# A change to a kernel

A Trainium2 kernel in raw Bass. Each change is traced through the code before it is run; then its result is given, and at the end why.

## The inputs

From the reference program:

~~~python
kernel_name = 'mk_macaron_d1_jaxref_r8_8a8c38'
~~~

The reference program's inputs, by name, type and shape:

~~~text
L0_attn_hidden_states: float32 [1, 1024, 512]
L0_attn_w_qkv: float32 [1536, 512]
L0_attn_q_ln_w: float32 [512]
L0_attn_q_ln_b: float32 [512]
L0_attn_k_ln_w: float32 [512]
L0_attn_k_ln_b: float32 [512]
L0_attn_w_out: float32 [512, 512]
L0_ffn_W_gate: float32 [1376, 512]
L0_ffn_W_up: float32 [1376, 512]
L0_ffn_W_down: float32 [512, 1376]
~~~

## The kernel

This version passes the check below. Parts that the changes do not touch are left out, as marked.

~~~python
from contextlib import ExitStack
import numpy as np
import concourse.bass as bass
from concourse import mybir
F32 = mybir.dt.float32
F32R = mybir.dt.float32r
BF16 = mybir.dt.bfloat16
ALU = mybir.AluOpType
ACT = mybir.ActivationFunctionType
AX_X = mybir.AxisListType.X
P = 128
S = 1024
D = 512
F = 1376
H = 32
HD = D // H
NT = S // P
DT = D // P
HALF = S // 2
HT = NT // 2
FT = -(-F // P)
QH = 4
NQ = H // QH
PARTS = 3
CLIP = 8.0
EPS = 1e-5
SCALE = HD ** -0.5
MASKED = -1e30
Q_RUNS = ((0, 3), (0, 2), (0, 1))
K_RUNS = ((0, 1), (0, 1), (0, 1), (1, 1), (1, 1), (2, 1))
N_PAIRS = 6
ROW_BIAS = N_PAIRS * HD
N_BIAS = 4 * PARTS
ROW_MAX = ROW_BIAS + N_BIAS
N_ROWS = ROW_MAX + PARTS
VC = HD + 1
VW = 32
SLOTS = 3
RING = 3
FFN_RAW = 3 * D
RAW_FFN = (0, 2 * FT)
PAIRS = (FT - 3) // 2
assert PAIRS == DT
LN_INSIDE = {(0, 0): 1, (0, 1): 2, (1, 0): 5}
MAX_CHUNKS = []
# ... lines 46 to 49 left out
KEY_GROUPS = [(b, kt, max(b * HALF, kt * P), kt // HT == b) for b in range(2) for kt in range((b + 1) * HT)]
NC = len(MAX_CHUNKS)
NG = len(KEY_GROUPS)
HALF_END = (HT - 1, NG - 1)
LAG = 6
def groups_of(s):
    return [p - LAG for p in range(NG) if (s > 0 or p >= LAG) and (s < NQ or p < LAG)]
def steps_of(s):
    uses = [[[] for _ in range(QH)] for _ in range(NG)]
    width = [(b + 1) * HALF - q0 for b, kt, q0, diag in KEY_GROUPS]
    work = [0.25 + (2 * width[p - LAG] + 3 * width[p - LAG - 1]) / HALF / 5 for p in range(NG)]
    if s < NQ - 1:
        chunks = [("max", (h, c)) for h in range(QH) for c in range(NC)]
        sizes = [0.2 + MAX_CHUNKS[c][2] / HALF for _, (h, c) in chunks]
        first = LAG if s == 0 else 0
        places, done, given = sum(work[first:]), 0, 0
        for p in range(first, NG):
            for h in range(QH):
                done += work[p] / QH
                while chunks and given + sizes[0] / 2 < done / places * sum_sizes(sizes, given):
                    uses[p][h].append(chunks.pop(0))
                    given += sizes.pop(0)
        uses[NG - 1][QH - 1] += chunks
    if 0 <= s < NQ:
        p = LAG if s == 0 else MAX_PLACE
        uses[p][0].insert(0, ("maxT", None))
    if s > 0:
        uses[OUT_PLACE[0]][1].append(("out", 0))
        uses[OUT_PLACE[1]][0].append(("out", 1))
    return uses
def sum_sizes(left, given):
    return sum(left) + given
OUT_PLACE = {1: LAG + 2, 0: (LAG + HT + 2) % NG}
MAX_PLACE = 1
def n_uses(s):
    return sum(len(uses) for place in steps_of(s) for uses in place)
def use_base(s):
    first = n_uses(-1)
    if isinstance(s, int) and s < 0:
        return 0
    if isinstance(s, int) and s == 0:
        return first
    if isinstance(s, int) and s == NQ:
        return use_base(NQ - 1) + n_uses(NQ - 1)
    return (s - 1) * n_uses(1) + (first + n_uses(0))
def macaron_block(nc, x_in, w_ffn, w_qkv, w_out, ln_w, ln_b, ident_in, ident_b_in, mask_in, bias_q, bias_k, out):
    ctx = ExitStack()
    with ctx:
        at = [-(-nc.sbuf_base // 64) * 64]
        def place(name, shape, dt, offset=None):
            size = int(np.prod(shape[1:])) * (2 if dt == BF16 else 4)
            if offset is None:
                offset, at[0] = at[0], -(-(at[0] + size) // 64) * 64
            return nc.alloc_sbuf_tensor_at(name, shape, dt, offset=offset)
        def region(size):
            start, at[0] = at[0], at[0] + size
            return start
        def sem(name):
            return ctx.enter_context(nc.semaphore(name))
        KB = 1024
        x_tok = place("x_tok", [P, NT, D], F32)
        xnT_at = region(32 * KB)
        xnT_hi = place("xnT_hi", [P, DT, S], F32R, xnT_at)
        xnT_lo = place("xnT_lo", [P, DT, S], F32R, xnT_at + 16 * KB)
        raw = place("raw", [P, 2, FFN_RAW], F32)
        xn = place("xn", [P, HT, D], F32)
        v_aug = place("v_aug", [P, NT, H * VC + HD], F32)
        ident = place("ident", [P, P], F32)
        ident_b = place("ident_b", [P, P], BF16)
        masks = place("masks", [P, 2, P], BF16)
        lnw = place("lnw", [P, 2, DT], F32)
        lnb = place("lnb", [P, 2, DT], F32)
        ln_stat = place("ln_stat", [P, 2, HT, 6], F32)
        ln_mv = place("ln_mv", [P, 2, HT, 2], F32)
        ln_var = place("ln_var", [P, 2, HT], F32)
        ln_rstd = place("ln_rstd", [P, 2, HT], F32)
        minus_half = place("minus_half", [P, HT], F32)
        qk_stat = place("qk_stat", [P, 2, 2, 6], F32)
        qk_mv = place("qk_mv", [P, 2, 2, 2], F32)
        qk_var = place("qk_var", [P, 2, 2], F32)
        qk_rstd = place("qk_rstd", [P, 2, 2], F32)
        A = region(40 * KB)
        gu_hi = place("gu_hi", [P, 2, 2, DT, P], F32R, A)
        gu_lo = place("gu_lo", [P, 2, 2, DT, P], F32R, A + 8 * KB)
        dn_hi = place("dn_hi", [P, 2, D], F32R, A + 16 * KB)
        dn_lo = place("dn_lo", [P, 2, D], F32R, A + 20 * KB)
        silu = place("silu", [P, 2, HALF], F32, A + 24 * KB)
        hid = place("hid", [P, 2, HALF], F32, A + 28 * KB)
        hid_hi = place("hid_hi", [P, 2, HALF], F32R, A + 32 * KB)
        hid_lo = place("hid_lo", [P, 2, HALF], F32R, A + 36 * KB)
        parts = place("parts", [P, 2, DT, 2, PARTS, 2 * P], BF16, A)
        attn = place("attn", [P, NT, D], F32, A)
        oT = place("oT", [P, 2, HALF], F32, A + 16 * KB)
        maxp = place("maxp", [P, QH, NC], F32, A + 20 * KB)
        maxv = place("maxv", [P, QH, NT], F32, A + 20 * KB + 512)
        maxr = place("maxr", [P, QH * NT], F32, A + 21 * KB)
        max_parts = place("max_parts", [P, PARTS, QH * NT], BF16, A + 21 * KB + 512)
        maxT = place("maxT", [PARTS * QH * NT, P], BF16, A + 22 * KB)
        rsum = place("rsum", [P, 2, HT, QH], F32, A + 23 * KB)
        wout_hi = place("wout_hi", [P, DT, D], F32R, A + 24 * KB)
        wout_lo = place("wout_lo", [P, DT, D], F32R, A + 32 * KB)
        B = region(72 * KB)
        wqk_hi = place("wqk_hi", [P, DT, 2 * D], F32R, B)
        wqk_lo = place("wqk_lo", [P, DT, 2 * D], F32R, B + 16 * KB)
        wv_hi = place("wv_hi", [P, DT, D], F32R, B + 32 * KB)
        wv_lo = place("wv_lo", [P, DT, D], F32R, B + 40 * KB)
        raw_qkv = place("raw_qkv", [P, DT, 3 * D], F32, B + 48 * KB)
        qk = place("qk", [P, 2, 2, D], F32, B + 48 * KB)
        qkT = place("qkT", [P, 2, 2, DT, P], F32, B + 56 * KB)
        qkT_rest = place("qkT_rest", [P, 2, 2, DT, P], F32, B + 64 * KB)
        rows = place("rows", [P, SLOTS, 2, QH, S], BF16, B)
        q_rows, k_rows = rows[:, :, 0], rows[:, :, 1]
        probs = place("probs", [P, 3, QH, HALF], F32, B + 48 * KB)
        v_quad = place("v_quad", [P, SLOTS, NT, QH * VC + HD], F32, xnT_at)
        aT_hi = place("aT_hi", [P, 2, DT, P], F32R, B)
        aT_lo = place("aT_lo", [P, 2, DT, P], F32R, B + 4 * KB)
        bank = [ctx.enter_context(nc.psum_tensor(f"bank{i}", [P, 512], F32)) for i in range(8)]
        gate_ps, up_ps, y_ps = bank[0:2], bank[2:4], bank[4:8]
        lnT_ps = {0: bank[0:4], 3: bank[4:6], 4: bank[0:4]}
        for l in LN_INSIDE.values():
            lnT_ps[l] = y_ps
        qk_ps, v_ps, qkT_ps = [bank[0:2], bank[2:4]], bank[4:6], bank[6:8]
        ring_a, ring_b, o_ps = bank[0:3], bank[3:6], bank[6:8]
        proj_ps, attnT_ps = bank[4:6], bank[6:8]
        qk_scr = nc.dram_tensor("qk_scr", (DT, 2, PARTS, P, S), BF16, kind="Internal").ap()
        max_scr = nc.dram_tensor("max_scr", (2, PARTS, QH * S), BF16, kind="Internal").ap()
        ident_loaded = sem("ident_loaded")
        const_in = sem("const_in")
        x_loaded = [sem(f"x_loaded{i}") for i in range(NT)]
        raw_in = [sem(f"raw_in{i}") for i in range(2)]
        raw_qkv_in = sem("raw_qkv_in")
# ... lines 181 to 185 left out
        wout_hi_done = sem("wout_hi_done")
        wout_lo_done = sem("wout_lo_done")
# ... lines 188 to 207 left out
        qk_done = sem("qk_done")
        v_done = sem("v_done")
        clipped = sem("clipped")
        v_clipped = sem("v_clipped")
# ... lines 212 to 214 left out
        qk_rs = sem("qk_rs")
        qk_normed = sem("qk_normed")
        qk_turned = sem("qk_turned")
        qkT_done = sem("qkT_done")
        part0_done = sem("part0_done")
        rest1_done = sem("rest1_done")
        part1_done = sem("part1_done")
        part2_done = sem("part2_done")
        parts_out = [sem(f"parts_out{i}") for i in range(2)]
        rows_in = [sem(f"rows_in{i}") for i in range(SLOTS)]
        v_in = [sem(f"v_in{i}") for i in range(SLOTS)]
        max_out = sem("max_out")
        max_in = [sem(f"max_in{i}") for i in range(SLOTS)]
        ring_a_done = sem("ring_a_done")
        ring_a_used = sem("ring_a_used")
        ring_b_done = sem("ring_b_done")
        probs_done = sem("probs_done")
        pv_done = sem("pv_done")
        oT_done = sem("oT_done")
# ... lines 234 to 240 left out
        out_sent = sem("out_sent")
        def atleast(eng, s, value):
            if not isinstance(value, int) or value > 0:
                eng.wait_ge(s, value)
        def wait_down(eng, half, k):
            if not isinstance(k, int) or k >= 2:
                eng.wait_ge(down_done, k + ((FT - 1) * half - 1))
            elif half and k == 0:
                eng.wait_ge(down_done, (FT - 1) * half)
            elif half:
                eng.wait_ge(y_done, HT * half)
        def wait_raw(eng, r0, k, parity):
            eng.wait_ge(raw_in[(r0 + parity) % 2], (k + (r0 - (r0 + parity) % 2 + 2)) * 8)
        def lnT_bank(l, t):
            return lnT_ps[l][t % len(lnT_ps[l])]
        last_use = use_base(NQ) + n_uses(NQ)
        def use_of(s, use):
            k = 0
            for place in steps_of(s if isinstance(s, int) else 1):
                for uses in place:
                    for this in uses:
                        k += 1
                        if this == use:
                            return use_base(s) + k
            raise ValueError(use)
        constants = ((ident_b, ident_b_in), (masks, mask_in), (lnw, ln_w), (lnb, ln_b))
        LN_BEHIND = NT - 1 - HT
        block = ctx.enter_context(nc.Block())
        @block.sync
        def _(sp):
            def load_x(t):
                sp.dma_start(x_tok[:, t, :], x_in[t * P:(t + 1) * P, :]).then_inc(x_loaded[t], 16)
            def load_raw(r, parity, src, width):
                atleast(sp, w_hi, 2 * r - 2)
                atleast(sp, w_lo, 2 * r - 2)
                sp.dma_start(raw[:, parity, 0:width], src).then_inc(raw_in[parity], 16)
            def load_first(n):
                load_raw(RAW_FFN[n], RAW_FFN[n] % 2, w_ffn[0], FFN_RAW)
            def load_ffn(n):
                for b in range(2):
# ... lines 281 to 286 left out
                    if n == 0 and b == 0:
                        sp.dma_start(raw_qkv[:, :, :], w_qkv).then_inc(raw_qkv_in, 16)
            for t in range(HT):
                load_x(t)
            sp.dma_start(ident[:, :], ident_in).then_inc(ident_loaded, 16)
            load_first(0)
            for t in range(HT, NT):
                load_x(t)
            for dst, src in constants:
                sp.dma_start(dst[tuple(slice(None) for _ in src.shape)], src).then_inc(const_in, 16)
            load_ffn(0)
            load_first(1)
            sp.wait_ge(ln_turned, HT * 4)
            sp.dma_start(xn[:, :, :], w_out).then_inc(raw_out_in, 16)
            for j in range(NT // 2):
                sp.wait_ge(part2_done, 2 * j + 2)
                sp.dma_start(qk_scr.rearrange("n c p r t -> r (n c p) t")[:, :, j * 2 * P:(j + 1) * 2 * P],
                             parts[:, j % 2].rearrange("r n c p t -> r (n c p) t")).then_inc(parts_out[j % 2], 16)
            for j in range(2):
                sp.wait_ge(parts_out[j], 16 * NT // 4)
            def load_rows(g):
                slot, n, heads = g % SLOTS, g * QH * HD // P, slice(g * QH % (P // HD), g * QH % (P // HD) + QH)
                for c, runs in ((0, Q_RUNS), (1, K_RUNS)):
                    row = 0
                    for part, length in runs:
                        src = qk_scr[n, c, part:part + length].rearrange("p (d h) t -> (p d) h t", d=HD)[:, heads, :]
                        sp.dma_start(rows[row:row + length * HD, slot, c, :, :], src).then_inc(rows_in[slot], 16)
                        row += length * HD
                sp.dma_start(rows[ROW_BIAS:ROW_MAX, slot, 0, :, :], bias_q[g]).then_inc(rows_in[slot], 16)
                sp.dma_start(rows[ROW_BIAS:N_ROWS, slot, 1, :, :], bias_k[g]).then_inc(rows_in[slot], 16)
            def load_v(g):
                sp.dma_start(v_quad[:, g % SLOTS, :, :],
                             v_aug[:, :, g * QH * VC:(g + 1) * QH * VC + HD]).then_inc(v_in[g % SLOTS], 16)
            def move_max(g):
                sp.wait_ge(ring_a_used, use_of(g, ("maxT", None)))
                if g >= 2:
                    sp.wait_ge(max_in[(g - 2) % SLOTS], 16 * ((g - 2) // SLOTS + 1))
                sp.dma_start(max_scr[g % 2].rearrange("p (r c) -> (p r) c", c=P), maxT[:, :]).then_inc(max_out, 16)
                sp.wait_ge(max_out, 16 * (g + 1))
                sp.dma_start(q_rows[ROW_MAX:N_ROWS, g % SLOTS, :, :],
                             max_scr[g % 2].rearrange("p (h t) -> p h t", h=QH)).then_inc(max_in[g % SLOTS], 16)
            load_rows(0)
            load_rows(1)
            sp.wait_ge(v_clipped, NT)
            for g in range(SLOTS - 1):
                load_v(g)
            for s in range(NQ):
                move_max(s)
                if s + 2 < NQ:
                    if s > 0:
                        sp.wait_ge(pv_done, NG * s)
                    load_rows(s + 2)
                    load_v(s + 2)
            load_ffn(1)
            for t in range(NT):
                sp.wait_ge(x_added, 2 * NT + t + 1)
                sp.dma_start(out[t * P:(t + 1) * P, :], x_tok[:, t, :]).then_inc(out_sent, 16)
            sp.wait_ge(out_sent, 16 * NT)
        @block.gpsimd
        def _(pool):
            pool.memset(minus_half[:, :], -0.5).then_inc(half_set, 1)
            pool.wait_ge(half_set, 1)
            def rsqrt(mv_ready, count, mv, var, rstd, eps_sem, rs_sem, done):
                pool.wait_ge(mv_ready, count)
                pool.tensor_scalar(var, mv, EPS, None, ALU.add).then_inc(eps_sem, 1)
                pool.wait_ge(eps_sem, done)
                pool.tensor_tensor(rstd, var, minus_half[:, 0:var.shape[1]], ALU.pow).then_inc(rs_sem, 1)
            def ln(l):
                b = l % 2
                for t in range(HT):
                    n = HT * l + t + 1
                    rsqrt(ln_mean, n, ln_mv[:, b, t, 1:2], ln_var[:, b, t:t + 1], ln_rstd[:, b, t:t + 1],
                          ln_eps, ln_rs, n)
            ln(0)
            pool.wait_ge(const_in, 16 * len(constants))
            for a in (lnw, lnb):
                pool.tensor_scalar(a[:, 0, :], a[:, 0, :], SCALE, None, ALU.mult).then_inc(q_scaled, 1)
            pool.memset(v_aug[:, :, :], 1.0).then_inc(v_ones, 1)
            for l in range(1, 4):
# ... lines 366 to 372 left out
        def _(pe):
            def three_pass(dst, a_hi, a_lo, b_hi, b_lo, start, stop):
                pe.matmul(dst, a_hi, b_hi, start=start, stop=False)
                pe.matmul(dst, a_hi, b_lo, start=False, stop=False)
                return pe.matmul(dst, a_lo, b_hi, start=False, stop=stop)
            def ln_turn(l, t):
                n, ps = HT * l + t, lnT_bank(l, t)
                pe.wait_ge(ln_normed, n + 1)
                if t >= len(lnT_ps[l]):
                    pe.wait_ge(ln_lo, n + 1 - len(lnT_ps[l]))
                for dt in range(DT):
                    ins = pe.transpose(ps[:, dt * P:(dt + 1) * P], xn[:, t, dt * P:(dt + 1) * P], ident[:, :])
                ins.then_inc(ln_turned, 1)
# ... lines 386 to 435 left out
            def project_qk(t):
# ... lines 437 to 441 left out
                else:
                    pe.wait_ge(ln_lo, HT * 3 + t - HT + 1)
                cols = slice(t * P, (t + 1) * P)
                for c in range(2):
                    atleast(pe, clipped, 2 * (t - 2) + c + 1)
                    for dt in range(DT):
                        w = slice(c * D, (c + 1) * D)
                        ins = three_pass(qk_ps[t % 2][c][:, :], xnT_hi[:, dt, cols], xnT_lo[:, dt, cols],
                                         wqk_hi[:, dt, w], wqk_lo[:, dt, w], dt == 0, dt == DT - 1)
                    ins.then_inc(qk_done, 1)
            def project_v(t):
                cols = slice(t * P, (t + 1) * P)
                atleast(pe, v_clipped, t - 1)
                for dt in range(DT):
                    ins = three_pass(v_ps[t % 2][:, :], xnT_hi[:, dt, cols], xnT_lo[:, dt, cols],
                                     wv_hi[:, dt, :], wv_lo[:, dt, :], dt == 0, dt == DT - 1)
                ins.then_inc(v_done, 1)
            def qk_turn(t):
                pe.wait_ge(qk_normed, t + 1)
                atleast(pe, qkT_done, t)
                for c in range(2):
                    for dt in range(DT):
                        ins = pe.transpose(qkT_ps[c][:, dt * P:(dt + 1) * P], qk[:, t % 2, c, dt * P:(dt + 1) * P],
                                           ident[:, :])
                ins.then_inc(qk_turned, 1)
            for t in range(NT):
                project_qk(t)
                if 0 < t <= HT // 2:
                    for c in range(2):
                        ln_turn(3, 2 * (t - 1) + c)
                if t == HT // 2 + 1:
                    pe.wait_ge(const_in, 16 * len(constants))
                if t > 0:
                    qk_turn(t - 1)
            for t in range(NT):
                if t == 2:
                    qk_turn(NT - 1)
                project_v(t)
            def ring_a_use(s, k, parity, use, slot, next_slot):
                kind, what = use
                ps = ring_a[(parity + k) % RING]
                atleast(pe, ring_a_used, use_base(s) + (k + 1 - RING))
                if kind == "max":
                    h, c = what
                    t, j, width, diag = MAX_CHUNKS[c]
                    ins = pe.matmul(ps[:, 0:width], q_rows[0:ROW_MAX, next_slot, h, t * P:(t + 1) * P],
                                    k_rows[0:ROW_MAX, next_slot, h, j * HALF:j * HALF + width],
                                    start=True, stop=diag is None)
                    if diag is not None:
                        ins = pe.matmul(ps[:, diag:diag + P], ident_b[:, :], masks[:, 0, :], start=False, stop=True)
                elif kind == "out":
                    b = what
                    pe.wait_ge(oT_done, s * 2 + (b - 1))
                    for t in range(HT):
                        ins = pe.transpose(ps[:, t * P:(t + 1) * P], oT[:, b, t * P:(t + 1) * P], ident[:, :])
                else:
                    pe.wait_ge(max_parts_done, s + 1)
                    ins = pe.transpose(ps[0:PARTS * QH * NT, 0:P // 2].bitcast(BF16),
                                       max_parts[:, :, :].rearrange("p a b -> p (a b)"), ident_b[:, :])
                ins.then_inc(ring_a_done, 1)
            def scores(s, u, h, slot):
                b, kt, q0, diag = KEY_GROUPS[u % NG]
                width = (b + 1) * HALF - q0
                ps = ring_b[(QH * u + h) % RING]
                atleast(pe, probs_done, s * (NG * QH) + (QH * u + h + 1 - RING))
                args = (ps[:, 0:width], k_rows[0:N_ROWS, slot, h, kt * P:(kt + 1) * P],
                        q_rows[0:N_ROWS, slot, h, q0:q0 + width])
                ins = pe.matmul(*args, start=True, stop=not diag)
                if diag:
                    ins = pe.matmul(ps[:, 0:P], ident_b[:, :], masks[:, 1, :], start=False, stop=True)
                ins.then_inc(ring_b_done, 1)
            def values(s, u, slot):
                b, kt, q0, diag = KEY_GROUPS[u % NG]
                pe.wait_ge(probs_done, s * (NG * QH) + QH * (u + 1))
                if kt == 0:
                    atleast(pe, oT_done, s * 2 + (b - 1 + 2 * (u // NG)))
                for h in range(QH):
                    ins = pe.matmul(o_ps[b][VW * h:VW * (h + 1), q0 - b * HALF:HALF],
                                    v_quad[:, slot, kt, h * VC:h * VC + VW], probs[:, u % 3, h, 0:(b + 1) * HALF - q0],
                                    start=kt == 0, stop=u % NG in HALF_END)
                ins.then_inc(pv_done, 1)
            def step(s, slot, parity, kind):
                next_slot = (slot + 1) % SLOTS
                if kind < NQ - 1:
                    rows_wait(s, next_slot, kind)
                k = 0
                for p, place in enumerate(steps_of(kind)):
                    u = p - LAG
                    active = kind >= 0 and u in groups_of(kind)
                    behind = kind > 0 and (active or u == 0) or active and u > 0
                    for h in range(QH):
                        for use in place[h]:
                            ring_a_use(s, k, parity, use, slot, next_slot)
                            k += 1
                        if h == QH - 1 and behind:
                            if u == 1 and kind < NQ:
                                v_wait(s, slot)
                            values(s, u - 1, (slot if u > 0 else slot - 1) % SLOTS)
                        if active:
                            if u == 0 and h == 0:
                                max_wait(s, slot)
                            scores(s, u, h, (slot if u >= 0 else slot - 1) % SLOTS)
            n_rows_dma = len(Q_RUNS) + len(K_RUNS) + 2
            def rows_wait(s, next_slot, kind):
                if isinstance(s, int):
                    pe.wait_ge(rows_in[next_slot], 16 * n_rows_dma * ((s + 1) // SLOTS + 1))
                else:
                    pe.wait_ge(rows_in[next_slot], loop_turn[0] * (16 * n_rows_dma) + 16 * n_rows_dma * loop_turn[1])
            def max_wait(s, slot):
                if isinstance(s, int):
                    pe.wait_ge(max_in[slot], 16 * (s // SLOTS + 1))
                else:
                    pe.wait_ge(max_in[slot], loop_turn[0] * 16 + 16 * loop_turn[2])
            def v_wait(s, slot):
                if isinstance(s, int):
                    pe.wait_ge(v_in[slot], 16 * (s // SLOTS + 1))
                else:
                    pe.wait_ge(v_in[slot], loop_turn[0] * 16 + 16 * loop_turn[2])
# ... lines 560 to 570 left out
            def attn_turn(t):
                pe.wait_ge(ring_a_used, last_use)
                atleast(pe, aT_lo_done, t - 1)
                for dt in range(DT):
                    ins = pe.transpose(attnT_ps[t % 2][:, dt * P:(dt + 1) * P], attn[:, t, dt * P:(dt + 1) * P],
                                       ident[:, :])
                ins.then_inc(attn_turned, 1)
            def out_project(t):
                pe.wait_ge(aT_lo_done, t + 1)
                atleast(pe, x_added, NT + t - 1)
                for dt in range(DT):
                    ins = three_pass(proj_ps[t % 2][:, :], aT_hi[:, t % 2, dt, :], aT_lo[:, t % 2, dt, :],
                                     wout_hi[:, dt, :], wout_lo[:, dt, :], dt == 0, dt == DT - 1)
                ins.then_inc(proj_done, 1)
            pe.wait_ge(wout_hi_done, 1)
            pe.wait_ge(wout_lo_done, 1)
            attn_turn(0)
            for t in range(NT):
# ... lines 589 to 596 left out
        def _(act):
            def ln_round(l, t):
                b, n = l % 2, HT * l + t
                cols = slice((b * HT + t) * P, (b * HT + t + 1) * P)
                act.wait_ge(ln_turned, n + 1)
                act.activation(xnT_hi[:, :, cols], lnT_bank(l, t)[:, :].rearrange("p (a b) -> p a b", b=P),
                               ACT.Copy).then_inc(ln_hi, 1)
            def hi_of(dst, src):
                act.activation(dst, src, ACT.Copy).then_inc(w_hi, 1)
            def ffn(n, b):
                r0, k0 = RAW_FFN[n] + b * FT, (2 * n + b) * FT
                def round_gate_up(k, parity):
                    slot, rs = (k0 + parity) % 2, (r0 + parity) % 2
                    wait_raw(act, r0, k, parity)
                    atleast(act, up_done, k + (k0 - 1))
                    hi_of(gu_hi[:, slot, :, :, :].rearrange("p a b c -> p (a b c)"), raw[:, rs, 0:2 * D])
                def round_down(k, parity):
                    slot, rs = (k0 + parity) % 2, (r0 + parity) % 2
                    wait_down(act, 2 * n + b, k)
                    hi_of(dn_hi[:, slot, :], raw[:, rs, 2 * D:])
                def step(k, parity, more=True):
                    slot = (k0 + parity) % 2
                    if more:
                        round_gate_up(k + 1, 1 - parity)
                    act.wait_ge(gate_done, k + (k0 + 1))
                    atleast(act, hid_done, k + (k0 - 1))
                    act.activation(silu[:, slot, :], gate_ps[slot][:, :], ACT.Silu).then_inc(silu_done, 1)
                    act.wait_ge(hid_done, k + (k0 + 1))
                    wait_down(act, 2 * n + b, k)
                    act.activation(hid_hi[:, slot, :], hid[:, slot, :], ACT.Copy).then_inc(hid_hi_done, 1)
                    if more:
                        round_down(k + 1, 1 - parity)
# ... lines 629 to 651 left out
            for t in range(NT):
# ... lines 653 to 664 left out
                if t % 2 == 0 and t >= 4:
                    act.wait_ge(parts_out[pair], 16)
                for c in range(2):
                    ins = act.activation(parts[:, pair, :, c, 0, cols], qkT[:, slot, c, :, :], ACT.Copy)
# ... lines 669 to 673 left out
            act.wait_ge(raw_out_in, 16)
            act.activation(wout_hi[:, :, :], xn[:, :, :], ACT.Copy).then_inc(wout_hi_done, 1)
            def read_outputs(s, b):
                act.wait_ge(pv_done, s * NG + (HALF_END[b] + 1))
                if not (isinstance(s, int) and s == 0):
                    act.wait_ge(ring_a_done, use_of(s, ("out", b)))
                act.activation(oT[:, b, :], o_ps[b][:, :], ACT.Copy).then_inc(oT_done, 1)
            def step(s, kind):
                for u in groups_of(kind):
                    b, kt, q0, diag = KEY_GROUPS[u % NG]
                    width = (b + 1) * HALF - q0
                    atleast(act, pv_done, s * NG + (u - 2))
                    for h in range(QH):
                        act.wait_ge(ring_b_done, s * (NG * QH) + (QH * u + h + 1))
                        act.activation(probs[:, u % 3, h, 0:width], ring_b[(QH * u + h) % RING][:, 0:width],
                                       ACT.Exp).then_inc(probs_done, 1)
                    if u == 0 and kind > 0:
                        read_outputs(s - 1, 1)
                    if u == HALF_END[0] + 1:
                        read_outputs(s, 0)
# ... lines 694 to 700 left out
            def attn_round(t):
                act.wait_ge(attn_turned, t + 1)
                atleast(act, proj_done, t - 1)
                act.activation(aT_hi[:, t % 2, :, :], attnT_ps[t % 2][:, :].rearrange("p (a b) -> p a b", b=P),
                               ACT.Copy).then_inc(aT_hi_done, 1)
# ... lines 706 to 714 left out
        def _(dve):
            def ln_stat_of(l, t):
                b = l % 2
                if l < 2:
                    dve.wait_ge(x_loaded[b * HT + t], 16)
                else:
                    dve.wait_ge(x_added, (l // 2 - 1) * NT + b * HT + t + 1)
                dve.bn_stats(ln_stat[:, b, t, :], x_tok[:, b * HT + t, :]).then_inc(ln_stats, 1)
                dve.wait_ge(ln_stats, HT * l + t + 1)
                dve.bn_aggr(ln_mv[:, b, t, :], ln_stat[:, b, t, :]).then_inc(ln_mean, 1)
            def ln_norm(l, t):
# ... lines 726 to 729 left out
                if l == 4:
                    dve.wait_ge(wout_lo_done, 1)
                dve.tensor_scalar(xn[:, t, :], x_tok[:, b * HT + t, :], ln_mv[:, b, t, 0:1],
                                  ln_rstd[:, b, t:t + 1], ALU.subtract, ALU.mult).then_inc(ln_normed, 1)
            def ln_rest(l, t):
                b, n = l % 2, HT * l + t
                cols = slice((b * HT + t) * P, (b * HT + t + 1) * P)
                dve.wait_ge(ln_hi, n + 1)
                dve.tensor_tensor(xnT_lo[:, :, cols], lnT_bank(l, t)[:, :].rearrange("p (a b) -> p a b", b=P),
                                  xnT_hi[:, :, cols].bitcast(F32), ALU.subtract).then_inc(ln_lo, 1)
            def each(f, l):
                for t in range(HT):
                    f(l, t)
            def lo_of(dst, src, hi):
                dve.tensor_tensor(dst, src, hi.bitcast(F32), ALU.subtract).then_inc(w_lo, 1)
            def ffn(n, b):
                r0, k0 = RAW_FFN[n] + b * FT, (2 * n + b) * FT
                def split_gate_up(k, parity):
                    slot, rs = (k0 + parity) % 2, (r0 + parity) % 2
                    wait_raw(dve, r0, k, parity)
                    dve.wait_ge(w_hi, k * 2 + (2 * r0 + 1))
                    atleast(dve, up_done, k + (k0 - 1))
                    lo_of(gu_lo[:, slot, :, :, :].rearrange("p a b c -> p (a b c)"), raw[:, rs, 0:2 * D],
                          gu_hi[:, slot, :, :, :].rearrange("p a b c -> p (a b c)"))
                def split_down(k, parity):
                    slot, rs = (k0 + parity) % 2, (r0 + parity) % 2
                    dve.wait_ge(w_hi, k * 2 + (2 * r0 + 2))
                    wait_down(dve, 2 * n + b, k)
                    lo_of(dn_lo[:, slot, :], raw[:, rs, 2 * D:], dn_hi[:, slot, :])
                def step(k, parity, more=True):
                    if more:
                        split_gate_up(k + 1, 1 - parity)
                    gated(k, parity)
                    if more:
                        split_down(k + 1, 1 - parity)
                def gated(k, parity):
# ... lines 766 to 775 left out
                    dve.tensor_tensor(hid_lo[:, slot, :], hid[:, slot, :], hid_hi[:, slot, :].bitcast(F32),
                                      ALU.subtract).then_inc(hid_lo_done, 1)
                if b == 0:
                    split_gate_up(0, 0)
# ... lines 780 to 794 left out
                with dve.Fori(0, PAIRS) as i:
                    step(i * 2 + 2, 0)
                    step(i * 2 + 3, 1)
                    if (n, b) == (0, 1):
                        for c, (lo, hi, cols) in enumerate(((wqk_lo, wqk_hi, slice(0, 2 * D)),
                                                            (wv_lo, wv_hi, slice(2 * D, 3 * D)))):
                            dve.wait_ge(wqkv_hi_done, i * 2 + (c + 1))
                            dve.tensor_tensor(lo[:, bass.ds(i, 1), :], raw_qkv[:, bass.ds(i, 1), cols],
                                              hi[:, bass.ds(i, 1), :].bitcast(F32),
                                              ALU.subtract).then_inc(wqkv_lo_done, 1)
                step(FT - 1, 0, more=b == 0)
            def add_y(n, b):
                for t in range(HT):
                    dve.wait_ge(y_done, HT * (2 * n + b) + t + 1)
                    dve.scalar_tensor_tensor(out=x_tok[:, b * HT + t, :], in0=y_ps[t][:, :], scalar=0.5,
                                             in1=x_tok[:, b * HT + t, :], op0=ALU.mult,
                                             op1=ALU.add).then_inc(x_added, 1)
# ... lines 812 to 819 left out
            def qk_clip(t):
                slot = t % 2
                for c in range(2):
                    dve.wait_ge(qk_done, 2 * t + c + 1)
                    atleast(dve, qk_turned, t - 1)
                    dve.tensor_scalar(qk[:, slot, c, :], qk_ps[slot][c][:, :], CLIP, -CLIP, ALU.min,
                                      ALU.max).then_inc(clipped, 1)
                for c in range(2):
                    dve.wait_ge(clipped, 2 * t + c + 1)
                    dve.bn_stats(qk_stat[:, slot, c, :], qk[:, slot, c, :]).then_inc(qk_stats, 1)
                for c in range(2):
                    dve.wait_ge(qk_stats, 2 * t + c + 1)
                    ins = dve.bn_aggr(qk_mv[:, slot, c, :], qk_stat[:, slot, c, :])
                ins.then_inc(qk_mean, 1)
            def qk_norm(t):
                slot = t % 2
                dve.wait_ge(qk_mean, t + 1)
                dve.wait_ge(qk_rs, t + 1)
                for c in range(2):
                    ins = dve.tensor_scalar(qk[:, slot, c, :], qk[:, slot, c, :], qk_mv[:, slot, c, 0:1],
                                            qk_rstd[:, slot, c:c + 1], ALU.subtract, ALU.mult)
                ins.then_inc(qk_normed, 1)
            def rest1(t):
                slot, pair, cols = t % 2, (t // 2) % 2, slice((t % 2) * P, (t % 2 + 1) * P)
                dve.wait_ge(part0_done, t + 1)
                atleast(dve, part2_done, t - 1)
                for c in range(2):
                    ins = dve.tensor_tensor(qkT_rest[:, slot, c, :, :], qkT[:, slot, c, :, :],
                                            parts[:, pair, :, c, 0, cols], ALU.subtract)
                ins.then_inc(rest1_done, 1)
            def rest2(t):
                slot, pair, cols = t % 2, (t // 2) % 2, slice((t % 2) * P, (t % 2 + 1) * P)
                dve.wait_ge(part1_done, t + 1)
                for c in range(2):
                    ins = dve.tensor_tensor(parts[:, pair, :, c, 2, cols], qkT_rest[:, slot, c, :, :],
                                            parts[:, pair, :, c, 1, cols], ALU.subtract)
                ins.then_inc(part2_done, 1)
            def v_clip(t):
                dve.wait_ge(v_done, t + 1)
                dve.tensor_scalar(v_aug[:, t, 0:H * VC].rearrange("p (h c) -> p h c", c=VC)[:, :, 0:HD],
                                  v_ps[t % 2][:, :].rearrange("p (h c) -> p h c", c=HD), CLIP, -CLIP, ALU.min,
                                  ALU.max).then_inc(v_clipped, 1)
            for t in range(NT):
                qk_clip(t)
                if t > 1:
                    rest2(t - 2)
                qk_norm(t)
                if t > 0:
                    rest1(t - 1)
                if t < HT // 2:
                    for c in range(2):
                        ln_rest(3, 2 * t + c)
            rest2(NT - 2)
            v_clip(0)
            rest1(NT - 1)
            v_clip(1)
            rest2(NT - 1)
            for t in range(2, NT):
                v_clip(t)
            dve.wait_ge(wout_hi_done, 1)
            dve.tensor_tensor(wout_lo[:, :, :], xn[:, :, :], wout_hi[:, :, :].bitcast(F32),
                              ALU.subtract).then_inc(wout_lo_done, 1)
            def ring_a_use(s, k, parity, use):
                kind, what = use
                ps = ring_a[(parity + k) % RING]
                dve.wait_ge(ring_a_done, use_base(s) + (k + 1))
                if kind == "max":
                    h, c = what
                    dve.reduce_max(maxp[:, h, c:c + 1], ps[:, 0:MAX_CHUNKS[c][2]], AX_X).then_inc(ring_a_used, 1)
                elif kind == "maxT":
                    atleast(dve, max_out, s * 16)
                    dve.tensor_copy(maxT[:, :], ps[0:PARTS * QH * NT, 0:P // 2].bitcast(BF16)).then_inc(ring_a_used, 1)
                else:
                    store_outputs(s - 1, what, ps)
            def split_max(s):
                n0 = s * 5
                dve.wait_ge(ring_a_used, use_base(s))
                dve.tensor_tensor(maxv[:, :, HT:NT], maxp[:, :, HT:NC:2], maxp[:, :, HT + 1:NC:2],
                                  ALU.max).then_inc(max_step, 1)
                dve.tensor_copy(maxv[:, :, 0:HT], maxp[:, :, 0:HT]).then_inc(max_step, 1)
                dve.wait_ge(max_step, n0 + 2)
                flat = maxv[:, :, :].rearrange("p h t -> p (h t)")
                dve.tensor_scalar(max_parts[:, 0, :], flat, -1.0, None, ALU.mult).then_inc(max_step, 1)
                dve.wait_ge(max_step, n0 + 3)
                dve.scalar_tensor_tensor(out=maxr[:, :], in0=flat, scalar=-1.0, in1=max_parts[:, 0, :], op0=ALU.mult,
                                         op1=ALU.subtract).then_inc(max_step, 1)
                dve.wait_ge(max_step, n0 + 4)
                dve.tensor_copy(max_parts[:, 1, :], maxr[:, :]).then_inc(max_step, 1)
                dve.wait_ge(max_step, n0 + 5)
                dve.tensor_tensor(max_parts[:, 2, :], maxr[:, :], max_parts[:, 1, :],
                                  ALU.subtract).then_inc(max_parts_done, 1)
            def store_outputs(s, b, ps):
                o = ps[:, :].rearrange("p (t h c) -> p t h c", t=HT, c=VW)
                dve.reciprocal(rsum[:, b, :, :], o[:, :, :, HD]).then_inc(rsum_done, 1)
                dve.wait_ge(rsum_done, s * 2 + (b + 1))
                if isinstance(s, int):
                    dst = attn[:, b * HT:(b + 1) * HT, s * QH * HD:(s + 1) * QH * HD]
                else:
                    dst = attn[:, b * HT:(b + 1) * HT, bass.ds(s * (QH * HD), QH * HD)]
                dve.tensor_tensor(dst.rearrange("p t (h c) -> p t h c", c=HD), o[:, :, :, 0:HD],
                                  rsum[:, b, :, :].unsqueeze(3).to_broadcast([P, HT, QH, HD]),
                                  ALU.mult).then_inc(ring_a_used, 1)
            def step(s, parity, kind):
                k = 0
                if 0 <= kind < NQ:
                    split_max(s)
                for place in steps_of(kind):
                    for uses in place:
                        for use in uses:
                            ring_a_use(s, k, parity, use)
                            k += 1
            parity0 = (n_uses(-1) + n_uses(0)) % RING
            step(-1, 0, -1)
            step(0, n_uses(-1) % RING, 0)
            with dve.Fori(0, (NQ - 2) // SLOTS) as i:
                for c in range(SLOTS):
                    step(i * SLOTS + (1 + c), parity0, 1)
            step(NQ - 1, parity0, NQ - 1)
            step(NQ, use_base(NQ) % RING, NQ)
            def attn_rest(t):
                dve.wait_ge(aT_hi_done, t + 1)
                dve.tensor_tensor(aT_lo[:, t % 2, :, :], attnT_ps[t % 2][:, :].rearrange("p (a b) -> p a b", b=P),
                                  aT_hi[:, t % 2, :, :].bitcast(F32), ALU.subtract).then_inc(aT_lo_done, 1)
            attn_rest(0)
            for t in range(NT):
# ... lines 945 to 957 left out
def _bf16_bits(a):
    return (np.ascontiguousarray(a, np.float32).view(np.uint32) >> 16).astype(np.uint16)
def _bf16_parts(a):
    rest, found = np.asarray(a, np.float32), []
    for _ in range(PARTS):
        part = (rest.view(np.uint32) & np.uint32(0xFFFF0000)).view(np.float32)
        found.append(part)
        rest = rest - part
    return found
# ... lines 967 to 979 left out
def _constants():
    eye = np.eye(P, dtype=np.float32)
    upper = np.triu(np.ones((P, P), np.float32), 1) * np.float32(MASKED)
    bias_q, bias_k = _bias_rows()
    return {"ident": eye, "ident_b": _bf16_bits(eye), "masks": _bf16_bits(np.stack([upper, upper.T], axis=1)),
            "bias_q": bias_q, "bias_k": bias_k}
def kernel(L0_attn_hidden_states, L0_attn_w_qkv, L0_attn_q_ln_w, L0_attn_q_ln_b, L0_attn_k_ln_w, L0_attn_k_ln_b,
# ... lines 987 to 1015 left out
    for name, a in arrays.items():
        arrays[name] = np.ascontiguousarray(a)
        ap = nc.dram_tensor(name, a.shape, mybir.dt.from_np(a.dtype), kind="ExternalInput").ap()
        args.append(ap.bitcast(BF16) if a.dtype == np.uint16 else ap)
    out = nc.dram_tensor("y", (S, D), F32, kind="ExternalOutput").ap()
    x, w_f, w_q, w_o, l_w, l_b, ident, ident_b, masks, bias_q, bias_k = args
# ... lines 1022 to 1025 left out
~~~

## The check

Each version is built for the chip and then run in the instruction-level simulator with its race detector on. The run must end, and the outputs must be finite and agree with the reference within bounds. A version can fail by a data race, a semaphore race, a deadlock, NaN or inf, wrong values, a read of memory that it has not written, or a refusal by the build. The simulator fills memory that was never written with NaN and refuses most reads of bytes that still belong to an earlier tile. The race detector takes semaphore waits and drains, with what follows from them, as order. Queue order serves between TensorE's matmuls and transposes, except in the row-tile case below; on another engine it does not order a compute instruction's write after an earlier compute instruction's read, whatever the distance. It also counts as data races, when nothing orders them, two engines on one PSUM bank and 32-partition quadrant, reads included; two matmuls from different row tiles of one tiling mode into one bank and quadrant; and two Pool instructions in which different Q7 cores both read or both write the same 16 partitions, the cores being counted from each operand's start partition. A wait on an engine's compute instruction covers its earlier compute instructions. Most reads of SBUF or PSUM bytes last written under another tensor's name are refused, padding included.

## Change 1, to the kernel above

~~~diff
--- before.py
+++ after.py
@@ -60,6 +60,11 @@
     work = [0.25 + (2 * width[p - LAG] + 3 * width[p - LAG - 1]) / HALF / 5 for p in range(NG)]
     if s < NQ - 1:
         chunks = [("max", (h, c)) for h in range(QH) for c in range(NC)]
+        if s < 0:
+            chunks.sort(key=lambda use: use[1][1] >= HT)
+        elif s == 0:
+            uses[0][0] += chunks[:WHILE_MOVED]
+            chunks = chunks[WHILE_MOVED:]
         sizes = [0.2 + MAX_CHUNKS[c][2] / HALF for _, (h, c) in chunks]
         first = LAG if s == 0 else 0
         places, done, given = sum(work[first:]), 0, 0
@@ -71,7 +76,7 @@
                     given += sizes.pop(0)
         uses[NG - 1][QH - 1] += chunks
     if 0 <= s < NQ:
-        p = LAG if s == 0 else MAX_PLACE
+        p = 0 if s == 0 else MAX_PLACE
         uses[p][0].insert(0, ("maxT", None))
     if s > 0:
         uses[OUT_PLACE[0]][1].append(("out", 0))
@@ -81,6 +86,8 @@
     return sum(left) + given
 OUT_PLACE = {1: LAG + 2, 0: (LAG + HT + 2) % NG}
 MAX_PLACE = 1
+EARLY = QH * HT
+WHILE_MOVED = 12
 def n_uses(s):
     return sum(len(uses) for place in steps_of(s) for uses in place)
 def use_base(s):
@@ -124,6 +131,7 @@
         ln_var = place("ln_var", [P, 2, HT], F32)
         ln_rstd = place("ln_rstd", [P, 2, HT], F32)
         minus_half = place("minus_half", [P, HT], F32)
+        maxp = place("maxp", [P, QH, NC], F32)
         qk_stat = place("qk_stat", [P, 2, 2, 6], F32)
         qk_mv = place("qk_mv", [P, 2, 2, 2], F32)
         qk_var = place("qk_var", [P, 2, 2], F32)
@@ -140,7 +148,6 @@
         parts = place("parts", [P, 2, DT, 2, PARTS, 2 * P], BF16, A)
         attn = place("attn", [P, NT, D], F32, A)
         oT = place("oT", [P, 2, HALF], F32, A + 16 * KB)
-        maxp = place("maxp", [P, QH, NC], F32, A + 20 * KB)
         maxv = place("maxv", [P, QH, NT], F32, A + 20 * KB + 512)
         maxr = place("maxr", [P, QH * NT], F32, A + 21 * KB)
         max_parts = place("max_parts", [P, PARTS, QH * NT], BF16, A + 21 * KB + 512)
@@ -168,7 +175,8 @@
         lnT_ps = {0: bank[0:4], 3: bank[4:6], 4: bank[0:4]}
         for l in LN_INSIDE.values():
             lnT_ps[l] = y_ps
-        qk_ps, v_ps, qkT_ps = [bank[0:2], bank[2:4]], bank[4:6], bank[6:8]
+        qk_ps, qkT_ps = [bank[0:2], bank[2:4]], bank[6:8]
+        v_ps = bank[4:6] + bank[3:4]
         ring_a, ring_b, o_ps = bank[0:3], bank[3:6], bank[6:8]
         proj_ps, attnT_ps = bank[4:6], bank[6:8]
         qk_scr = nc.dram_tensor("qk_scr", (DT, 2, PARTS, P, S), BF16, kind="Internal").ap()
@@ -221,6 +229,7 @@
         part1_done = sem("part1_done")
         part2_done = sem("part2_done")
         parts_out = [sem(f"parts_out{i}") for i in range(2)]
+        rows_early = sem("rows_early")
         rows_in = [sem(f"rows_in{i}") for i in range(SLOTS)]
         v_in = [sem(f"v_in{i}") for i in range(SLOTS)]
         max_out = sem("max_out")
@@ -264,6 +273,9 @@
                             return use_base(s) + k
             raise ValueError(use)
         constants = ((ident_b, ident_b_in), (masks, mask_in), (lnw, ln_w), (lnb, ln_b))
+        V_LEAD = len(v_ps)
+        n_rows_dma = len(Q_RUNS) + len(K_RUNS) + 2
+        early = [use for place in steps_of(-1) for uses in place for use in uses][:EARLY]
         LN_BEHIND = NT - 1 - HT
         block = ctx.enter_context(nc.Block())
         @block.sync
@@ -298,22 +310,29 @@
             load_first(1)
             sp.wait_ge(ln_turned, HT * 4)
             sp.dma_start(xn[:, :, :], w_out).then_inc(raw_out_in, 16)
-            for j in range(NT // 2):
-                sp.wait_ge(part2_done, 2 * j + 2)
-                sp.dma_start(qk_scr.rearrange("n c p r t -> r (n c p) t")[:, :, j * 2 * P:(j + 1) * 2 * P],
-                             parts[:, j % 2].rearrange("r n c p t -> r (n c p) t")).then_inc(parts_out[j % 2], 16)
-            for j in range(2):
-                sp.wait_ge(parts_out[j], 16 * NT // 4)
-            def load_rows(g):
+            def load_rows(g, tok=slice(0, S), landed=None):
+                landed = landed or rows_in[g % SLOTS]
                 slot, n, heads = g % SLOTS, g * QH * HD // P, slice(g * QH % (P // HD), g * QH % (P // HD) + QH)
                 for c, runs in ((0, Q_RUNS), (1, K_RUNS)):
                     row = 0
                     for part, length in runs:
-                        src = qk_scr[n, c, part:part + length].rearrange("p (d h) t -> (p d) h t", d=HD)[:, heads, :]
-                        sp.dma_start(rows[row:row + length * HD, slot, c, :, :], src).then_inc(rows_in[slot], 16)
+                        src = qk_scr[n, c, part:part + length].rearrange("p (d h) t -> (p d) h t", d=HD)[:, heads, tok]
+                        sp.dma_start(rows[row:row + length * HD, slot, c, :, tok], src).then_inc(landed, 16)
                         row += length * HD
-                sp.dma_start(rows[ROW_BIAS:ROW_MAX, slot, 0, :, :], bias_q[g]).then_inc(rows_in[slot], 16)
-                sp.dma_start(rows[ROW_BIAS:N_ROWS, slot, 1, :, :], bias_k[g]).then_inc(rows_in[slot], 16)
+                sp.dma_start(rows[ROW_BIAS:ROW_MAX, slot, 0, :, tok], bias_q[g][:, :, tok]).then_inc(landed, 16)
+                sp.dma_start(rows[ROW_BIAS:N_ROWS, slot, 1, :, tok], bias_k[g][:, :, tok]).then_inc(landed, 16)
+            for j in range(NT // 2):
+                sp.wait_ge(part2_done, 2 * j + 2)
+                if j >= 2:
+                    sp.wait_ge(parts_out[j % 2], 16)
+                sp.dma_start(qk_scr.rearrange("n c p r t -> r (n c p) t")[:, :, j * 2 * P:(j + 1) * 2 * P],
+                             parts[:, j % 2].rearrange("r n c p t -> r (n c p) t")).then_inc(parts_out[j % 2], 16)
+                if j == 2:
+                    sp.wait_ge(parts_out[1], 16)
+                    sp.wait_ge(qk_done, 2 * NT)
+                    load_rows(0, slice(0, HALF), rows_early)
+            for j in range(2):
+                sp.wait_ge(parts_out[j], 16 * NT // 4)
             def load_v(g):
                 sp.dma_start(v_quad[:, g % SLOTS, :, :],
                              v_aug[:, :, g * QH * VC:(g + 1) * QH * VC + HD]).then_inc(v_in[g % SLOTS], 16)
@@ -325,7 +344,7 @@
                 sp.wait_ge(max_out, 16 * (g + 1))
                 sp.dma_start(q_rows[ROW_MAX:N_ROWS, g % SLOTS, :, :],
                              max_scr[g % 2].rearrange("p (h t) -> p h t", h=QH)).then_inc(max_in[g % SLOTS], 16)
-            load_rows(0)
+            load_rows(0, slice(HALF, S))
             load_rows(1)
             sp.wait_ge(v_clipped, NT)
             for g in range(SLOTS - 1):
@@ -451,9 +470,11 @@
                     ins.then_inc(qk_done, 1)
             def project_v(t):
                 cols = slice(t * P, (t + 1) * P)
-                atleast(pe, v_clipped, t - 1)
+                if t == V_LEAD - 1:
+                    pe.wait_ge(clipped, 2 * NT)
+                atleast(pe, v_clipped, t - (V_LEAD - 1))
                 for dt in range(DT):
-                    ins = three_pass(v_ps[t % 2][:, :], xnT_hi[:, dt, cols], xnT_lo[:, dt, cols],
+                    ins = three_pass(v_ps[t % V_LEAD][:, :], xnT_hi[:, dt, cols], xnT_lo[:, dt, cols],
                                      wv_hi[:, dt, :], wv_lo[:, dt, :], dt == 0, dt == DT - 1)
                 ins.then_inc(v_done, 1)
             def qk_turn(t):
@@ -473,10 +494,6 @@
                     pe.wait_ge(const_in, 16 * len(constants))
                 if t > 0:
                     qk_turn(t - 1)
-            for t in range(NT):
-                if t == 2:
-                    qk_turn(NT - 1)
-                project_v(t)
             def ring_a_use(s, k, parity, use, slot, next_slot):
                 kind, what = use
                 ps = ring_a[(parity + k) % RING]
@@ -499,6 +516,15 @@
                     ins = pe.transpose(ps[0:PARTS * QH * NT, 0:P // 2].bitcast(BF16),
                                        max_parts[:, :, :].rearrange("p a b -> p (a b)"), ident_b[:, :])
                 ins.then_inc(ring_a_done, 1)
+            for t in range(NT):
+                if t == V_LEAD:
+                    qk_turn(NT - 1)
+                if t >= HT:
+                    if t == HT:
+                        pe.wait_ge(rows_early, 16 * n_rows_dma)
+                    for k in range(EARLY // HT * (t - HT), EARLY // HT * (t - HT + 1)):
+                        ring_a_use(-1, k, 0, early[k], None, 0)
+                project_v(t)
             def scores(s, u, h, slot):
                 b, kt, q0, diag = KEY_GROUPS[u % NG]
                 width = (b + 1) * HALF - q0
@@ -531,7 +557,8 @@
                     behind = kind > 0 and (active or u == 0) or active and u > 0
                     for h in range(QH):
                         for use in place[h]:
-                            ring_a_use(s, k, parity, use, slot, next_slot)
+                            if kind >= 0 or k >= EARLY:
+                                ring_a_use(s, k, parity, use, slot, next_slot)
                             k += 1
                         if h == QH - 1 and behind:
                             if u == 1 and kind < NQ:
@@ -541,7 +568,6 @@
                             if u == 0 and h == 0:
                                 max_wait(s, slot)
                             scores(s, u, h, (slot if u >= 0 else slot - 1) % SLOTS)
-            n_rows_dma = len(Q_RUNS) + len(K_RUNS) + 2
             def rows_wait(s, next_slot, kind):
                 if isinstance(s, int):
                     pe.wait_ge(rows_in[next_slot], 16 * n_rows_dma * ((s + 1) // SLOTS + 1))
@@ -857,7 +883,7 @@
             def v_clip(t):
                 dve.wait_ge(v_done, t + 1)
                 dve.tensor_scalar(v_aug[:, t, 0:H * VC].rearrange("p (h c) -> p h c", c=VC)[:, :, 0:HD],
-                                  v_ps[t % 2][:, :].rearrange("p (h c) -> p h c", c=HD), CLIP, -CLIP, ALU.min,
+                                  v_ps[t % V_LEAD][:, :].rearrange("p (h c) -> p h c", c=HD), CLIP, -CLIP, ALU.min,
                                   ALU.max).then_inc(v_clipped, 1)
             for t in range(NT):
                 qk_clip(t)
@@ -869,16 +895,6 @@
                 if t < HT // 2:
                     for c in range(2):
                         ln_rest(3, 2 * t + c)
-            rest2(NT - 2)
-            v_clip(0)
-            rest1(NT - 1)
-            v_clip(1)
-            rest2(NT - 1)
-            for t in range(2, NT):
-                v_clip(t)
-            dve.wait_ge(wout_hi_done, 1)
-            dve.tensor_tensor(wout_lo[:, :, :], xn[:, :, :], wout_hi[:, :, :].bitcast(F32),
-                              ALU.subtract).then_inc(wout_lo_done, 1)
             def ring_a_use(s, k, parity, use):
                 kind, what = use
                 ps = ring_a[(parity + k) % RING]
@@ -891,6 +907,20 @@
                     dve.tensor_copy(maxT[:, :], ps[0:PARTS * QH * NT, 0:P // 2].bitcast(BF16)).then_inc(ring_a_used, 1)
                 else:
                     store_outputs(s - 1, what, ps)
+            v_clip(0)
+            rest2(NT - 2)
+            v_clip(1)
+            rest1(NT - 1)
+            v_clip(2)
+            rest2(NT - 1)
+            for t in range(V_LEAD, NT):
+                if t >= HT:
+                    for k in range(EARLY // HT * (t - HT), EARLY // HT * (t - HT + 1)):
+                        ring_a_use(-1, k, 0, early[k])
+                v_clip(t)
+            dve.wait_ge(wout_hi_done, 1)
+            dve.tensor_tensor(wout_lo[:, :, :], xn[:, :, :], wout_hi[:, :, :].bitcast(F32),
+                              ALU.subtract).then_inc(wout_lo_done, 1)
             def split_max(s):
                 n0 = s * 5
                 dve.wait_ge(ring_a_used, use_base(s))
@@ -926,7 +956,8 @@
                 for place in steps_of(kind):
                     for uses in place:
                         for use in uses:
-                            ring_a_use(s, k, parity, use)
+                            if kind >= 0 or k >= EARLY:
+                                ring_a_use(s, k, parity, use)
                             k += 1
             parity0 = (n_uses(-1) + n_uses(0)) % RING
             step(-1, 0, -1)
~~~

### Trace

1. Hunks in order.
- `steps_of`: kind -1 sorts chunks with `c >= HT` last; kind 0 puts 12 chunks in place 0, and its `maxT` moves from place 6 to place 0.
- New constants `EARLY` = 16 and `WHILE_MOVED` = 12.
- `maxp` leaves A+20K for its own 192 bytes.
- `v_ps` becomes banks 4, 5, 3.
- New semaphore `rows_early`; `V_LEAD` = 3, `n_rows_dma` and `early` are hoisted.
- SP: `load_rows` takes a token slice, with a half load of slot 0 at j == 2.
- PE: `project_v` waits change; `qk_turn(7)` moves to t == 3; 16 ring uses interleave with `project_v(4..7)`; `step` skips those.
- DVE: the tail is reordered, early ring uses are interleaved, and `step` skips them.

2. Use lists. `split_max` slices give NC = 12, so there are 48 chunks; `KEY_GROUPS` gives NG = 12. After the stable sort the first 16 entries are exactly c = 0..3 for the four heads, and they are popped in order. Kind 0: place 0 holds `maxT`, then 12 chunks; the other 36 fall in places 6..11. `n_uses(0)` remains 49, `use_base(0)` = 48, `use_base(1)` = 97, and the parities stay 0, 0, 1. `use_of(0, maxT)` is 49, which `move_max(0)` waits for. PE and DVE both walk `steps_of`, so their k values agree.

3. Space. x_tok 16K, xnT 32K, raw 12K, xn 8K, v_aug 17.5K, A 40K and B 72K make 197.5K; small tensors add about 2.3K. The 192 new bytes leave about 8K under the usable 208K before the small base, so the growth is minor. All 48 columns of `maxp` are written under that name before `split_max(0)`, which waits `ring_a_used` 48.

4. Does the early DMA overwrite live weights? Slot 0 of `rows` is 2*4*1024*2 = 16K at B, exactly `wqk_hi`. SP waits `qk_done` 16, the last increment of `project_qk(7)`. `wqk_lo` is slot 1 and `wv_hi`/`wv_lo` slot 2, neither touched by this load. Overwriting is ordered after the last matmul reader.

5. Is `qk_scr` ready for tokens 0:512? They come from j = 0 and j = 1. Before issuing j = 2, SP waits `parts_out[0]` 16, when only j = 0 has incremented it. Then `parts_out[1]` 16 can come only from j = 1. The j = 2 and j = 3 stores write tokens 512..1023, disjoint from the read. ACT's wait of 16 at t = 4 precedes part2_done 6, which gates j = 2; its wait at t = 6 precedes j = 3 likewise. Each threshold has one source.

6. Are all bytes of an early matmul written? It reads partitions 0:108. The DMAs give q rows 0..95 and 96..107, and k rows 0..95 and 96..110, for tokens 0:512. MAX_CHUNKS is in omitted lines; the `split_max` slices and `j * HALF` indexing imply one chunk per t < 4, within keys 0:512. Eleven DMAs give 176, which is `16 * n_rows_dma`. `bias_q[g]` was copied onto a three-dimensional destination, so `[:, :, tok]` matches; `_bias_rows` is unseen. PE waited `const_in` at t = 3 of the qk loop, covering `ident_b` and `masks`.

7. Does the second load collide with early matmuls? `load_rows(0, slice(HALF, S))` writes columns 512..1023 only, while early reads stop at 511. It supplies `rows_in[0]` = 176, the value `rows_wait(-1, 0, -1)` needs before k = 16. `load_rows(1)` covers `wqk_lo`, also after `qk_done` 16.

8. PSUM. Bank 3 belongs to `qk_ps[1][1]`; `project_v(2)` first waits `clipped` 16, so its DVE readers are finished. That wait also frees banks 0, 1 and 2 before early k = 0..2. t = 3 waits `v_clipped` 1 for bank 4, t = 4 waits 2 for bank 5, t = 5 waits 3 for bank 3, and t = 7 waits 5 for bank 5. Early k = 3 waits `ring_a_used` 1, k = 15 waits 13, and step -1 continues at k = 16 with 14. Does `scores` later hit bank 3 under `v_clip(5)`? It follows `max_wait`, whose chain passes DVE's `split_max(0)`, issued after every v_clip and with completion waits; closed.

9. DVE order: could the new tail deadlock? By loop end `rest1(6)` has completed, so PE passed `qk_turn(6)`. `project_v(0..2)` need only `clipped` 16, already issued on DVE, so `v_clip(0)` cannot block. PE then issues `qk_turn(7)` without needing any v_clip, needing only `qk_normed` 8 and `qkT_done` 7. `rest2(6)`, `rest1(7)` and `rest2(7)` obtain their ACT parts (some ACT lines are omitted) whichever order ACT takes, since `v_clip(1)` and `v_clip(2)` have producers ahead of `qk_turn(7)`.

10. Interleaving by hand. PE t = 3: `qk_turn(7)`, `project_v(3)`. t = 4: `rows_early`, k = 0..3, `project_v(4)`. DVE: `v_clip(3)`, k = 0..3, `v_clip(4)`. PE k = 3 waits DVE k = 0, which needs only PE k = 0. Last trip: PE k = 12..15 wait used 10..13; DVE reaches them after `v_clip(6)`, produced by `project_v(6)`. SP needs only part2_done 6, from `rest2(5)` inside the qk loop, and `qk_done` 16, so no cycle passes through `rows_early`.

11. A aliases: `parts` fills A..A+24K. Early `reduce_max` now writes outside it, while the last parts may still be stored. `split_max(0)` writes `maxv` and `max_parts` there; it needs used 48, hence k >= 16, `rows_in[0]`, and SP's waits of 32 on both `parts_out`. Without the move of `maxp`, this would have collided.

12. Step 0: could its place 0 chunks overwrite `maxp` before `split_max(0)` reads it? `split_max` waits `max_step` 2 after both reads. PE's `maxT` waits `max_parts_done` 1, produced before DVE asks for `ring_a_done` 49. Chunks read slot 1 after `rows_in[1]` 176. Scores at place 6 wait `max_in[0]`, fed by `move_max(0)`.

13. Names: `v_ps` is a list concatenation; `ring_a_use` is defined before its early calls on both engines; `store_outputs` is not called there. The removed hoisted lines carried no waits, and `wout_hi_done` 1 is still waited.

14. Weighing: no fault was found. The riskiest access is the early write of slot 0 over `wqk_hi`, with scratch reads before all stores finish; `sp.wait_ge(qk_done, 2 * NT)` and the two `parts_out` waits close it. The forecast is a pass, with residual doubt in omitted ACT lines.

Verdict before the run: it passes the check (chance of passing: 91 in 100).

### Result

The version passed the check.

## Why change 1 passed

A near version failed with a data race:

~~~text
RaceCondition: Single-core race (core 0)
READ(parts_77) without proper synchronization with prior op WRITE(maxp_80) which is DVE instruction #269, but this READ is only synchronized with DVE instructions through #267. The current op is SDMA packets on HWDGE queue of SP (qSPDynamicHW) engines 0,1,2,3,4,5,6,7,8,9,10,11,12,13,14,15 (#52 on engine 0).
Prior Instruction I-6762 : DVE TensorReduce wait:S[ring_a_done]>=1 out=[dt.float32@maxp_80_set:[[48, 128], [1, 1]]] in=[dt.float32@bank0_set:[[512, 128], [1, 128]]] op=AluOpType.max axis=AxisListType.X  update:S[ring_a_used]++1
[cut]
~~~

From that version to this one:

~~~diff
--- before.py
+++ after.py
@@ -132,4 +132,5 @@
         ln_rstd = place("ln_rstd", [P, 2, HT], F32)
         minus_half = place("minus_half", [P, HT], F32)
+        maxp = place("maxp", [P, QH, NC], F32)
         qk_stat = place("qk_stat", [P, 2, 2, 6], F32)
         qk_mv = place("qk_mv", [P, 2, 2, 2], F32)
@@ -148,5 +149,4 @@
         attn = place("attn", [P, NT, D], F32, A)
         oT = place("oT", [P, 2, HALF], F32, A + 16 * KB)
-        maxp = place("maxp", [P, QH, NC], F32, A + 20 * KB)
         maxv = place("maxv", [P, QH, NT], F32, A + 20 * KB + 512)
         maxr = place("maxr", [P, QH * NT], F32, A + 21 * KB)
~~~

The most fragile place is the memory of `maxp`. `parts` holds 2·4·2·3·256 BF16 values, 24576 bytes per partition, so it fills A to A+24K. The old `maxp` at `A + 20 * KB` lay inside `parts[:, 1]`, the source of the j = 3 store.

Before the change, the first `reduce_max` followed a matmul behind `rows_wait`. SP issued those loads only after waiting 32 on both `parts_out`. The early matmuls wait for `rows_early` instead, whose loads are issued before the j = 3 store. That store can therefore still be reading when DVE reduces chunk 0.

The near version shows this: an SP-queue DMA reads `parts_77` against `WRITE(maxp_80)`, a TensorReduce waiting `ring_a_done` >= 1. DVE is covered through #267, which is likely the end of `rest2(7)`, counted by `part2_done` 8. The write is #269, with `v_clip(3)` likely between. Waiting for `part2_done` orders the store after its producers and does not hold later DVE writes until the store has read.

`maxp = place("maxp", [P, QH, NC], F32)` with no offset gives it 192 bytes of its own. The deciding rule comes from the code and the message: a compute instruction may write an alias, on bytes that a DMA reads under the old tensor's name, only after that DMA's read is known to be complete.

On a chip. No chip run of this version is shown, and a pass in the simulator leaves that open.

The trace in hindsight. Step 11 decided it: the early `reduce_max` writes outside A while the last `parts` are stored, and `maxv` and `max_parts` stay behind the waits of 32. Its conditional, "Without the move of `maxp`, this would have collided", is what the near run reports. Recounted: 16 early uses, `use_base(1)` 97, 11 DMAs giving 176, 16K per `rows` slot, bank 3 for `project_v(2)` and `project_v(5)`. Step 6 inferred `MAX_CHUNKS` and left `_bias_rows` unseen; steps 5 and 9 leaned partly on omitted ACT lines. The pass settles for the simulator that the bias slices build, that the early operands are written, and that the ACT order does not deadlock.

To carry over. When compute is moved ahead of a wait on outgoing DMAs, compare the byte range of each result it writes with the sources of DMAs still in flight. A wait for the producers of such a source does not cover the DMA's own read.
